# A change to a kernel

A Trainium2 kernel in raw Bass for eight cores. Each change is traced through the code before it is run; then its result is given, and at the end why.

## The inputs

The reference program's inputs, by name, type and shape, before any split over the cores:

~~~text
x: float32 [32, 128, 128]
ctx_1024: float32 [32, 120, 128]
itok_BxS2_0_2047: int32 [32, 120]
mask_SxS2_ik1: int32 [128, 120]
mask_1x1xSxS2_ik0: int32 [1, 1, 128, 120]
L0_xattn_Wq: float32 [128, 128]
L0_xattn_bq: float32 [128]
L0_xattn_Wk: float32 [128, 128]
L0_xattn_bk: float32 [128]
L0_xattn_Wv: float32 [128, 128]
L0_xattn_bv: float32 [128]
L0_xattn_Wp: float32 [128, 128]
L0_xattn_bp: float32 [128]
L0_ffn_fast_b: float32 [16, 16]
L0_ffn_w_fc: float32 [512, 128]
L0_ffn_w_proj: float32 [128, 512]
L0_ffn_u: float32 [512, 16]
L0_ffn_v: float32 [16, 128]
L0_ffn_gate: float32 []
L1_xattn_Wq: float32 [128, 128]
L1_xattn_Wk: float32 [128, 128]
L1_xattn_Wv: float32 [128, 128]
L1_ffn_Wg: float32 [128, 8]
L1_ffn_gamma: float32 [8, 128]
L1_ffn_beta: float32 [8, 128]
L1_ffn_W1: float32 [8, 128, 512]
L1_ffn_b1: float32 [8, 512]
L1_ffn_W2: float32 [8, 512, 128]
L1_ffn_b2: float32 [8, 128]
L2_xattn_Wq: float32 [8, 8]
L2_xattn_Wk: float32 [8, 8]
L2_xattn_Wv: float32 [8, 8]
L2_xattn_Wo: float32 [128, 128]
L2_xattn_bo: float32 [128]
L2_ffn_norm_g: float32 [128]
L2_ffn_norm_b: float32 [128]
L2_ffn_slot_g: float32 [128]
L2_ffn_slot_b: float32 [128]
L2_ffn_scale: float32 [1]
L2_ffn_slot_embeds: float32 [16, 64, 128]
L2_ffn_Wg: float32 [16, 128, 256]
L2_ffn_bg: float32 [16, 256]
L2_ffn_Wu: float32 [16, 128, 256]
L2_ffn_bu: float32 [16, 256]
L2_ffn_Wd: float32 [16, 256, 128]
L2_ffn_bd: float32 [16, 128]
L3_xattn_Wq: float32 [128, 128]
L3_xattn_bq: float32 [128]
L3_xattn_Wk: float32 [128, 128]
L3_xattn_bk: float32 [128]
L3_xattn_Wv: float32 [128, 128]
L3_xattn_bv: float32 [128]
L3_xattn_Wo: float32 [128, 128]
L3_xattn_bo: float32 [128]
L3_ffn_scale: float32 [128]
L3_ffn_centroids: float32 [8, 128]
L3_ffn_up_w: float32 [8, 128, 512]
L3_ffn_down_w: float32 [8, 256, 128]
~~~

## The kernel

This version passes the check below. Parts that the changes do not touch are left out, as marked.

~~~python
from contextlib import ExitStack
import numpy as np
import concourse.bass as bass
from concourse import mybir
F32 = mybir.dt.float32
BF16 = mybir.dt.bfloat16
F16 = mybir.dt.float16
I32 = mybir.dt.int32
ALU = mybir.AluOpType
ACT = mybir.ActivationFunctionType
AX = mybir.AxisListType
NCORES = 8
NBATCH, N, D = 32, 128, 128
S2 = 120
NB = NBATCH // NCORES
T = NB * N
H, HD = 16, 8
E1, F1 = 8, 512
E2, SL2, F2 = 16, 64, 256
NS = E2 * SL2
# ... lines 21 to 24 left out
WS = 16.0
# ... lines 26 to 33 left out
    at, out = 0, {}
# ... lines 35 to 39 left out
KEEP, N_KEEP = columns(rank=E1, selh=H, sel=E1, v1=D, wg1=E1, gamma=E1, beta=E1, b2=E1, b1=4 * E1, norm_g=1,
                       norm_b=1, slot_g=1, slot_b=1, scale3=1, bd=E2, cent=E3, bgu=4 * E2, bq3=1, bk3=1)
# ... lines 42 to 49 left out
per("a1", mv=9, rs=3, xn=3 * NB, xn_ps=3, xnt=3, xb=1, kv_ps=2, k=2, vv=1, kexp=1, kn=3, q_ps=1, q=3, exp=1, qk=3,
    kvs_ps=2, qt_ps=1, kvm=1, qt=1, num_ps=2, o=3, ot_ps=1, ot=1, proj_ps=1, x=2, h_ps=4, relu=4, sq=4, dn_ps=1,
    v1_ps=1, v1_sb=1, t_ps=1, t_sb=1, s_ps=1, nm=2, p=1, pt_ps=1, pt=1, pv_ps=1, done=1)
per("at", mv=3, rs=1, xn=NB, xn_ps=2, xnt=2, xb=1, q_ps=2, qh=2, ql=2, qx_ps=2 * NK, qe=NK // 2 + NK, qf=NK // 2, s1_ps=NB * NJ, mx=NB * (NJ + 1),
    mxt_ps=NB, nh=NB, nm=NB, s2_ps=UNITS, exp=2 * UNITS, etl=UNITS - LAST, etd=LAST, pv_ps=UNITS, on=2 * NB, ot_ps=3, ot=3, proj_ps=3, done=3)
per("mn", mv=4, rs=2, xh=NB, xh_ps=1)
per("my", xn=NB)
per("m1", xx=1, xn_ps=1, xht=2, xlo=1, sc_ps=1, top=22, e2=1, cw_ps=1, cwt=1, cb_ps=E1, cbc=E1, ring=4 * E1,
# ... lines 58 to 64 stand in the diff
CHUNK, PIECE = 2048, 512
SPLIT = 3 * E2 * F2 + 2 * E3 * F3 + E3 * F3
PIECES = SPLIT // PIECE
PREP = dict(
# ... lines 69 to 74 left out
            "ke3_ps", "ke3_ps", "ke3_ps", "ke3_ps", "v3_ps", "set_ps", "set_ps"))
def pieces(e, c):
    counts = {(i, j): 2 if j == 2 else 1 for i in range(1, E1 + 1) for j in range(4) if (i, j) > (1, 0)}
    first = sum(n for step, n in counts.items() if step < (e, c))
# ... lines 79 to 87 stand in the diff
    def v(name, k):
        return PER[name] * RUN.get(stage, {}).get(name[:2], 0) + k
    return v
def build(nc, t, out):
    ctx = ExitStack()
    with ctx:
# ... lines 94 to 97 left out
        sem = semaphores("", PER)
# ... lines 99 to 109 left out
        WG = sb("WG", [D, E2, F2])
        WU = sb("WU", [D, E2, F2])
# ... lines 112 to 116 left out
        SET = sb("SET", [D, NS])
# ... lines 118 to 143 left out
        BUS = sb("BUS", [128, 2 * E2])
# ... lines 145 to 148 left out
        SGB = sb("SGB", [D, 2])
# ... lines 150 to 154 left out
        ONB = sb("ONB", [2, 128], BF16)
# ... lines 156 to 158 left out
        X = sb("X", [128, NB, D])
# ... lines 160 to 162 left out
        VA = dict(a2=sb("VA2", [S2, NB, H, 2 * (HD + 1)], F16), a3=sb("VA3", [S2, NB, H, 2 * (HD + 1)], F16))
# ... lines 164 to 193 left out
        R2 = aa(1024, 2048, 4, T)
# ... lines 195 to 202 left out
        MHT = sb("MHT", [128, NB, D])
        CWT = sb("CWT", [2 * E1, T], F16)
# ... lines 205 to 210 left out
        CBC = ma(0, 2048, 4, T)
        HID = ma(4480, 2048, 4, T)
        YT = aa(0, 512)
        ACC = ma(6656, 512, NB, N)
        SLS = ma(0, 4096).bitcast(F16).rearrange("p (e a n) -> p e a n", e=E2, a=2)
        SLT = [m.rearrange("p (a n) -> p a n", a=2) for m in (ANT[:, :, :].rearrange("p b n -> p (b n)"), ma(6176, 512))]
        ES = ma(0, 8 * NB * (D + 1), 8, NB, D + 1)
# ... lines 218 to 230 stand in the diff
        MXH = SM4[:, 1, :].bitcast(BF16)[:, 0:NB]
        CWF = SMALL[:, 0:2].rearrange("p a b e -> p (a b e)").rearrange("p (b a) -> p b a", b=NB)
        CWH = SMALL[:, 2:3].rearrange("p a b e -> p (a b e)").bitcast(F16)[:, 0:NB * E1].rearrange("p (b a) -> p b a", b=NB)
        NM2 = sb("NM2", [128, 8, NB])
# ... lines 235 to 255 left out
        def piece(p):
# ... lines 257 to 263 left out
            dst = whole[:, n * p:n * p + n, :]
# ... lines 265 to 276 left out
        ABS = SET[:, :].rearrange("p (a f) -> p a f", a=2)
        HALF = aa(3584, 1024, 2, F0)
        SCL = [m[:, :, :].rearrange("p b n -> p (b n)") for m in (MH, MHT)]
# ... lines 280 to 290 left out
        def bank(k, lo=0, hi=512, rows=128):
            return PS[0:rows, k, lo:hi]
        def half4(k):
            return PS[:, k, 0:2 * N].rearrange("p (b n) -> p b n", b=2)
# ... lines 295 to 301 stand in the diff
        def _(pool):
            def rstd(v, fam, j=0):
                if fam == "mn":
                    pool.wait_ge(sem["mn_mv"], v("mn_mv", 3))
# ... lines 306 to 310 left out
            pool.memset(ONB[:, :], 1.0)
# ... lines 312 to 320 left out
            pool.tensor_tensor(X[:, :, :], X[:, :, :], BC[:, BP0, :].unsqueeze(1).to_broadcast([128, NB, D]),
                               ALU.add).then_inc(sem["a1_xb"], 1)
            def split(stage, src):
                high, low = (VA[stage][:, :, :, at:at + HD].rearrange("p b h d -> p (b h) d") for at in (0, HD + 1))
# ... lines 325 to 328 left out
                pool.tensor_tensor(low, src, high, ALU.subtract).then_inc(by(made), 1)
            pool.wait_ge(loaded["ct"], 16)
            pool.wait_ge(*ready("k2h"))
            pool.tensor_tensor(KHL["a2"][:, 1, :], CT[:, :, :].rearrange("p b n -> p (b n)"), KHL["a2"][:, 0, :],
                               ALU.subtract).then_inc(by("k2l"), 1)
# ... lines 334 to 336 left out
            def step(ins):
                own[0] += 1
                ins.then_inc(chain["pool"], 1)
                pool.wait_ge(chain["pool"], own[0])
# ... lines 341 to 347 left out
            w, half, scale = mid("pj"), HALF[:, 1, :], SCL[1]
# ... lines 349 to 352 left out
            pool.tensor_tensor(WPJ[:, :, :].rearrange("p c d -> p (c d)"), half, scale, ALU.mult).then_inc(by("wpj"), 1)
# ... lines 354 to 370 left out
            def attention(stage, bias):
# ... lines 372 to 374 left out
                pool.tensor_tensor(X[:, :, :], X[:, :, :], BC[:, bias, :].unsqueeze(1).to_broadcast([128, NB, D]),
                                   ALU.add).then_inc(sem["at_xb"], 1)
                for u in range(UNITS - LAST):
# ... lines 378 to 380 left out
                    pool.tensor_tensor(ETL[u % 3][0:S2], ET[u % 2][0:S2], ETH[u % 3][0:S2], ALU.subtract).then_inc(sem["at_etl"], 1)
            def m1():
# ... lines 383 to 386 left out
                for s in range(M1N):
                    if s == 3:
                        pool.wait_ge(sem["my_xn"], v("my_xn", NB))
                        pool.tensor_tensor(X[:, :, :], X[:, :, :], AN[:, :, :], ALU.add).then_inc(sem["m1_xx"], 1)
            def m2():
                v = turn("m2")
                rstd(v, "mn")
                for s in range(M2N):
# ... lines 395 to 401 left out
                    if j == 0 and 0 <= k < 8:
                        pool.wait_ge(sem["m2_high"], v("m2_high", k + 1))
                        dst = SLS[:, 2 * k:2 * k + 2, :, :]
                        pool.tensor_tensor(dst[:, :, 1, :], SLT[k % 2], dst[:, :, 0, :], ALU.subtract).then_inc(sem["m2_low"], 1)
                    e, j = divmod(s - M2E, 3)
                    n = 2 * e + j - 1
                    if j < 2 and 0 <= n < 2 * E2:
                        pool.wait_ge(sem["m2_high"], v("m2_high", 8 + n + 1))
                        dst = HTS[n // 2 % 2][:, n % 2, :, :]
                        pool.tensor_tensor(dst[:, 1, :], HT[n // 2 % 2][:, n % 2, :], dst[:, 0, :], ALU.subtract).then_inc(sem["m2_low"], 1)
            def m3():
                v = turn("m3")
                rstd(v, "mn")
                for s in range(M3N):
                    if s == 3:
                        pool.wait_ge(sem["my_xn"], v("my_xn", NB))
                        pool.tensor_tensor(X[:, :, :], X[:, :, :], AN[:, :, :], ALU.add).then_inc(sem["m3_xx"], 1)
                    n, j = divmod(s - 11, 2)
                    n -= 1
                    if j == 0 and 0 <= n < 2 * E3:
                        pool.wait_ge(sem["m3_high"], v("m3_high", n + 1))
                        pool.tensor_tensor(HMS[n % 4][:, 1, :], HM[n % 2], HMS[n % 4][:, 0, :], ALU.subtract).then_inc(sem["m3_low"], 1)
# ... lines 424 to 429 left out
        def _(act):
            def copy(dst, src, name):
                act.activation(dst, src, ACT.Copy).then_inc(sem[name], 1)
# ... lines 433 to 439 left out
            act.activation(kq, kq, ACT.Exp).then_inc(sem["a1_kexp"], 1)
# ... lines 441 to 449 left out
            act.activation(QK[:, 0, :, :], QK[:, 0, :, :], ACT.Exp).then_inc(sem["a1_exp"], 1)
# ... lines 451 to 454 left out
            act.activation(HALF[:, 1, :], SCL[1], ACT.Copy, scale=0.5).then_inc(by("half"), 1)
# ... lines 456 to 488 left out
            act.activation(AQT[:, :, :], bank4(1), ACT.Copy, scale=float(D) ** -0.5).then_inc(sem["a1_t_sb"], 1)
# ... lines 490 to 499 left out
            for k in range(2):
                act.wait_ge(*ready("set_ps", k + 1))
                act.activation(SET[:, 512 * k:512 * k + 512], bank(5 + k), ACT.Identity, bias=SGB[:, 1:2],
                               scale=SGB[:, 0:1]).then_inc(by("set"), 1)
            def attention(stage):
                v = turn(stage)
                def after(name, k=1):
                    act.wait_ge(sem["at_" + name], v("at_" + name, k))
# ... lines 508 to 532 left out
                for u in range(UNITS):
# ... lines 534 to 537 left out
                    act.activation(ET[u % 2][0:S2].rearrange("p (a h) n -> p a (h n)", a=2), src, ACT.Exp,
                                   scale=float(HD) ** -0.5).then_inc(sem["at_exp"], 1)
# ... lines 540 to 543 left out
                    act.activation(ETH[u % 3][0:S2].rearrange("p (a h) n -> p a (h n)", a=2), src, ACT.Exp,
                                   scale=float(HD) ** -0.5).then_inc(sem["at_exp"], 1)
# ... lines 546 to 551 left out
            def m1():
                v = turn("m1")
                for s in range(M1N):
# ... lines 555 to 559 left out
                    if s >= 11:
# ... lines 561 to 572 left out
                        for p in pieces(e, c):
# ... lines 574 to 576 left out
                            act.activation(high_half, src, ACT.Copy, scale=WS).then_inc(by("wh"), 1)
                        if (e, c) == (1, 0):
                            act.wait_ge(sem["m1_top"], v("m1_top", 14))
                            act.activation(SM4[:, 3, :], SM4[:, 2, :], ACT.Exp).then_inc(sem["m1_e2"], 1)
                        if (e, c) == (2, 0):
                            act.wait_ge(sem["m1_cw_ps"], v("m1_cw_ps", 1))
                            copy(CWT[:, :], bank(3, 0, T, 2 * E1), "m1_cwt")
                        for k in range(E1):
                            if (e, c) == (max(k, 2), min(k + 1, 3)):
# ... lines 586 to 588 left out
                                copy(CBC[:, k % 4, :], bank(1 + k % 3), "m1_cbc")
            def m2():
                v = turn("m2")
                def after(name, k=1):
                    act.wait_ge(sem["m2_" + name], v("m2_" + name, k))
                for s in range(M2N):
                    if s == 0:
                        act.wait_ge(sem["mn_xh_ps"], v("mn_xh_ps", 1))
                        act.activation(MHT[:, :, :], bank4(0), ACT.Identity, bias=vec("norm_b"),
                                       scale=vec("norm_g")).then_inc(sem["m2_xpt"], 1)
                    e, j = divmod(s - M2E, 3)
                    n = 2 * e + j - 1
                    if j < 2 and 0 <= n < 2 * E2:
                        after("ht", n + 1)
                        if n >= 4:
                            after("dn_ps", n // 2 - 1)
                        act.activation(HTS[n // 2 % 2][:, n % 2, 0, :], HT[n // 2 % 2][:, n % 2, :], ACT.Copy).then_inc(sem["m2_high"], 1)
                    if 0 <= e < E2 and j < 2:
# ... lines 607 to 613 stand in the diff
                        after("dn_ps", f + 1)
                        if f >= 4:
                            after("es_ps", f // 2 - 1)
                        act.activation(EO[f // 2 % 2][:, :, SL2 * (f % 2):SL2 * (f % 2) + SL2],
                                       bank(6, 0, 256).rearrange("p (b s) -> p b s", b=NB), ACT.Identity, scale=WS ** -2,
                                       bias=vec("bd", f)).then_inc(sem["m2_eo"], 1)
                    if j == 1 and e % 2 == 0 and 4 <= e <= E2 + 2:
# ... lines 621 to 623 left out
                        copy(ES[:, k, :, 0:D], bank4(7), "m2_es")
                    k, j = divmod(s - 2, 2)
                    if j == 0 and 0 <= k < 8:
                        after("mx", k + 1)
                        if k >= 5:
                            after("pd_ps", k - 4)
                        for b in range(NB):
                            last = act.activation(ED[k % 5][:, b, :], bank(LOGITS[k % 4], 128 * b, 128 * b + 128), ACT.Exp,
                                                  bias=NM2[:, k, b:b + 1], accum_out=ZZ2[:, k, b:b + 1])
                        last.then_inc(sem["m2_ex"], 1)
                    k, j = divmod(s - 7, 2)
                    if j == 0 and 0 <= k < 8:
                        after("pd_ps", k + 1)
                        if k >= 2:
                            after("sl_ps", k - 1)
                        copy(PD[k % 2][:, :, :], bank4(TURNED), "m2_pd")
                    k, j = divmod(s - 11, 2)
# ... lines 641 to 660 stand in the diff
                for s in range(M3N):
                    if s == 4:
                        act.wait_ge(sem["mn_xh_ps"], v("mn_xh_ps", 1))
                        act.activation(MHT[:, :, :], bank4(1), ACT.Copy, scale=vec("scale3")).then_inc(sem["m3_xpt"], 1)
                        act.activation(SQT[:, :, :], bank4(1), ACT.Square, scale=vec("scale3")).then_inc(sem["m3_xpt"], 1)
                        act.activation(MHS[:, 0, :], bank(1), ACT.Copy, scale=vec("scale3")).then_inc(sem["m3_xpt"], 1)
                    if s == 8:
                        act.wait_ge(sem["m3_oh_ps"], v("m3_oh_ps", 1))
                        copy(OHT[0:E3, :], bank(3, 0, T, E3), "m3_oht")
                    e, j = divmod(s - 11, 4)
                    if 0 <= e < E3 and j % 2 == 0:
# ... lines 672 to 675 left out
                        act.activation(SG[n % 2], bank(UPS[2 * n % 5]), ACT.Tanh, scale=0.5 / WS).then_inc(sem["m3_silu"], 1)
                    n, j = divmod(s - 11, 2)
# ... lines 678 to 683 left out
                    if s == M3N - 3:
                        act.wait_ge(sem["m3_dn_ps"], v("m3_dn_ps", 2 * E3))
                        act.activation(YT3[:, :, :], bank4(4), ACT.Copy, scale=0.5 * WS ** -2).then_inc(sem["m3_yt"], 1)
# ... lines 687 to 692 left out
        def _(dve):
            own = [0]
            def step(ins):
                own[0] += 1
                ins.then_inc(chain["vector"], 1)
                dve.wait_ge(chain["vector"], own[0])
            def stats(v, fam, j, x, eps=None, begun=False):
# ... lines 700 to 709 left out
                if fam == "mn":
                    dve.tensor_scalar(MF[:, 0, :], AMV[:, :, 1], 1.0 + eps, eps * LN_EPS, ALU.mult,
                                      ALU.add).then_inc(sem["mn_mv"], 1)
                dve.tensor_scalar(AVE[:, :], AMV[:, :, 1], LN_EPS, None, ALU.add).then_inc(sem[f"{fam}_mv"], 1)
# ... lines 714 to 718 left out
            def low(k):
                dve.wait_ge(*ready("w1h", k + 1))
                half = slice(E1 // 2 * k, E1 // 2 * k + E1 // 2)
                dve.tensor_tensor(W1S[:, half, F1:2 * F1], W1G, W1S[:, half, 0:F1], ALU.subtract).then_inc(by("w1l"), 1)
            def a1():
                v = turn("a1")
                x = X
                def after(name, k=1):
                    dve.wait_ge(sem["a1_" + name], k)
# ... lines 728 to 735 left out
                dve.tensor_tensor(kq, bank4(3, 128, S2), BC[0:S2, BK0, :].unsqueeze(1).to_broadcast([S2, NB, D]),
                                  ALU.add).then_inc(sem["a1_k"], 1)
                after("k", 1)
                step(dve.tensor_reduce(high, heads, AX.X, ALU.max))
                dve.tensor_tensor(heads, heads, high.unsqueeze(2).to_broadcast([S2, 64, HD]), ALU.subtract).then_inc(sem["a1_k"], 1)
                after("kv_ps", 2)
                dve.wait_ge(*ready("ones"))
                dve.tensor_tensor(VV[0:S2, :, 0:D], bank4(0, 128, S2), BC[0:S2, BV0, :].unsqueeze(1).to_broadcast([S2, NB, D]),
                                  ALU.add).then_inc(sem["a1_vv"], 1)
# ... lines 745 to 747 left out
                dve.tensor_tensor(q, bank4(2), BC[:, BQ0, :].unsqueeze(1).to_broadcast([128, NB, D]), ALU.add).then_inc(sem["a1_q"], 1)
                after("q", 1)
                dve.tensor_reduce(QKM[:, 0:64], qheads, AX.X, ALU.max).then_inc(sem["a1_q"], 1)
                after("q", 2)
                dve.tensor_tensor(qheads, qheads, QKM[:, 0:64].unsqueeze(2).to_broadcast([128, 64, HD]),
                                  ALU.subtract).then_inc(sem["a1_q"], 1)
                after("kexp")
                dve.tensor_reduce(total, heads, AX.X, ALU.add).then_inc(sem["a1_kn"], 1)
# ... lines 756 to 758 left out
                dve.tensor_reduce(QKS[:, 0:64], qheads, AX.X, ALU.add).then_inc(sem["a1_qk"], 1)
# ... lines 760 to 802 left out
                dve.tensor_tensor(OO[:, :, :], OO[:, :, :], QK[:, 0, :, :], ALU.add).then_inc(sem["a1_o"], 1)
# ... lines 804 to 808 left out
                dve.scalar_tensor_tensor(WFC[:, :], bank(7), GATE, ABS[:, 0, :], ALU.mult, ALU.add).then_inc(by("wfc"), 1)
# ... lines 810 to 813 left out
                dve.tensor_tensor(x[:, :, :], bank4(3), x[:, :, :], ALU.add).then_inc(sem["a1_x"], 1)
# ... lines 815 to 825 left out
                dve.tensor_scalar(SRS, SMV[:, :, 1], LN_EPS, None, ALU.add).then_inc(by("slot_mv"), 1)
# ... lines 827 to 841 left out
                dve.scalar_tensor_tensor(KHL["a3"][:, 1, :], bank(7, 0, NB * S2), vec("bk3"), KHL["a3"][:, 0, :], ALU.add,
                                         ALU.subtract).then_inc(by("k3l"), 1)
# ... lines 844 to 848 left out
                dve.tensor_tensor(x[:, :, :], bank4(1), x[:, :, :], ALU.add).then_inc(sem["a1_x"], 1)
# ... lines 850 to 856 left out
                dve.tensor_tensor(SS[:, :, :], bank4(3, S2), MB1[:, :].unsqueeze(1).to_broadcast([128, NB, S2]),
                                  ALU.add).then_inc(sem["a1_nm"], 1)
                after("nm", 1)
                dve.tensor_reduce(NM1[:, :], SS[:, :, :], AX.X, ALU.max, negate=True).then_inc(sem["a1_nm"], 1)
                low(0)
                dve.wait_ge(*ready("v3_ps"))
                dve.tensor_tensor(V32[0:S2], bank4(4, D, S2), BC[0:S2, BV3, :].unsqueeze(1).to_broadcast([S2, NB, D]),
                                  ALU.add).then_inc(by("v3"), 1)
# ... lines 865 to 871 left out
            def attention(stage, prev):
                v = turn(stage)
                x = X
                def after(name, k=1):
                    dve.wait_ge(sem["at_" + name], v("at_" + name, k))
# ... lines 877 to 879 left out
                for h in range(2):
                    after("qh", h + 1)
                    at = slice(2 * N * h, 2 * N * h + 2 * N)
                    if stage == "a2":
                        dve.tensor_tensor(QHL[:, 1, at], bank((1, 7)[h], 0, 2 * N), QHL[:, 0, at], ALU.subtract).then_inc(sem["at_ql"], 1)
                    else:
                        dve.scalar_tensor_tensor(QHL[:, 1, at], bank((1, 7)[h], 0, 2 * N), vec("bq3"), QHL[:, 0, at], ALU.add,
                                                 ALU.subtract).then_inc(sem["at_ql"], 1)
# ... lines 888 to 897 left out
                def highest(b, r):
                    for i in (2 * r, 2 * r + 1):
                        j, n = ORDER[i], NJ * b + i
                        after("s1_ps", n + 1)
                        dve.tensor_reduce(MX[:, b, NK * j:NK * j + NK], bank(n % 2 + (6 if (b, r) == (0, 1) else 0), 0, NK * S2).rearrange("p (h k) -> p h k", h=NK),
                                          AX.X, ALU.max, negate=True).then_inc(sem["at_mx"], 1)
                highest(0, 0)
                for b in range(NB):
# ... lines 906 to 912 left out
                    dve.scalar_tensor_tensor(NMX[:, b, :], HI[:, b % 2, :], NEGL[:, :], bank(6, 0, N), ALU.mult,
                                             ALU.add).then_inc(sem["at_nm"], 1)
# ... lines 915 to 918 left out
                for u in range(UNITS - LAST, UNITS):
                    after("exp", 2 * u + 2)
                    after("pv_ps", u - 2)
                    dve.tensor_tensor(ETL[u % 3][0:S2], ET[u % 2][0:S2], ETH[u % 3][0:S2], ALU.subtract).then_inc(sem["at_etd"], 1)
# ... lines 923 to 926 left out
                dve.tensor_tensor(x[:, 0:2, :], half4(1), x[:, 0:2, :], ALU.add).then_inc(sem["at_done"], 1)
# ... lines 928 to 931 left out
                for b, k in ((2, 3), (3, 0)):
                    after("proj_ps", b)
                    dve.tensor_tensor(x[:, b, :], bank(k, 0, N), x[:, b, :], ALU.add).then_inc(sem["at_done"], 1)
# ... lines 935 to 949 left out
            def m1():
                v = turn("m1")
                x = X
                def after(name, k=1):
                    dve.wait_ge(sem["m1_" + name], v("m1_" + name, k))
# ... lines 955 to 957 left out
                for s in range(M1N):
                    head(s, v, x, 1e-6, "a1_done")
                    if s == 4:
                        after("xht", 1)
                        flat = MHT[:, :, :].rearrange("p b n -> p (b n)").bitcast(F16)
                        dve.tensor_tensor(flat[:, T:2 * T], bank(1), flat[:, 0:T], ALU.subtract).then_inc(sem["m1_xlo"], 1)
# ... lines 964 to 982 left out
                    if s == 8:
# ... lines 984 to 992 left out
                        dve.tensor_tensor(CWF[:, :, E1:2 * E1], SMALL[:, 12], CWH, ALU.subtract).then_inc(sem["m1_top"], 1)
                    if s == 9:
                        low(1)
                    for p in pieces(*divmod(s - 11, 4)):
                        dve.wait_ge(*ready("wh", p + 1))
                        src, high_half, low_half = piece(p)
                        dve.scalar_tensor_tensor(low_half, src, WS, high_half, ALU.mult, ALU.subtract).then_inc(by("wl"), 1)
                    if s >= 11 + 7 and (s - 11) % 4 == 3:
# ... lines 1001 to 1005 left out
                        dst = ACC[:, :, :].rearrange("p b n -> p (b n)") if e == 0 else YT[:, :]
                        dve.scalar_tensor_tensor(dst, bank((4, 0)[e % 2]), vec("b2", e), CBC[:, e % 4, :],
                                                 ALU.add, ALU.mult).then_inc(sem["m1_t"], 1)
                        if e:
                            after("t", e + 1)
                            dve.tensor_tensor(ACC[:, :, :].rearrange("p b n -> p (b n)"), ACC[:, :, :].rearrange("p b n -> p (b n)"),
                                              YT[:, :], ALU.add).then_inc(sem["m1_acc"], 1)
                    if s == M1N - 1:
                        after("y_ps")
                        after("xx")
                        dve.tensor_tensor(x[:, :, :], bank4(5), x[:, :, :], ALU.add).then_inc(sem["m1_done"], 1)
            def m2():
                v = turn("m2")
                x = X
                def after(name, k=1):
                    dve.wait_ge(sem["m2_" + name], v("m2_" + name, k))
                for s in (0, 2):
                    head(s, v, x, LN_EPS, None, alone=False)
                for s in range(M2N):
# ... lines 1025 to 1033 stand in the diff
                        after("lt_ps", k + 1)
# ... lines 1035 to 1043 stand in the diff
                        dve.reciprocal(RZ2[:, k, :], ZZ2[:, k, :]).then_inc(sem["m2_rz"], 1)
                    k, j = divmod(s - 9, 2)
                    if j == 0 and 0 <= k < 8:
                        after("sl_ps", k + 1)
                        if k >= 2:
                            after("low", k - 1)
# ... lines 1050 to 1068 stand in the diff
                step(last)
                for b in range(NB):
                    at = (D + 1) * (b % 2)
                    last = dve.scalar_tensor_tensor(x[:, b, :], bank(2 + b // 2, at, at + D), NR2[:, b:b + 1],
                                                    x[:, b, :], ALU.mult, ALU.add)
                last.then_inc(sem["m2_done"], 1)
            def m3():
                v = turn("m3")
                x = X
                def after(name, k=1):
                    dve.wait_ge(sem["m3_" + name], v("m3_" + name, k))
# ... lines 1080 to 1082 left out
                for s in range(M3N):
                    head(s, v, x, 1e-6, None)
                    if s == 6:
                        after("ds_ps")
                        link(dve.tensor_tensor(SMALL[:, 0], bank(2, 0, NB * E3).rearrange("p (b e) -> p b e", b=NB),
                                               CSB[:, :].unsqueeze(1).to_broadcast([128, NB, E3]), ALU.add), 1)
                        link(dve.tensor_reduce(SM4[:, 0, :], SMALL[:, 0], AX.X, ALU.min), 2)
# ... lines 1090 to 1097 left out
                        dve.tensor_tensor(MHS[:, 1, :], MHT[:, :, :].rearrange("p b n -> p (b n)"), MHS[:, 0, :],
                                          ALU.subtract).then_inc(sem["m3_top"], 1)
                    for e in range(E3):
                        if s == max(10, 11 + 4 * e - 4):
# ... lines 1102 to 1105 left out
                            dve.tensor_tensor(XM[e % 2], MHS, bank(e % 2).unsqueeze(1).to_broadcast([128, 2, T]), ALU.mult).then_inc(sem["m3_xm"], 1)
                    e, j = divmod(s - 11, 4)
                    if 0 <= e < E3 and j % 2 == 0:
# ... lines 1109 to 1115 left out
                        dve.scalar_tensor_tensor(HM[n % 2], bank(UPS[(2 * n + 1) % 5]), 1.0 / WS, SG[n % 2], ALU.mult, ALU.mult).then_inc(sem["m3_hm"], 1)
                    if s == M3N - 1:
                        after("y_ps")
                        after("xx")
                        dve.tensor_tensor(x[:, :, :], bank4(5), x[:, :, :], ALU.add).then_inc(sem["m3_out"], 1)
# ... lines 1121 to 1127 left out
        def _(pe):
# ... lines 1129 to 1142 left out
            def warm(k, n):
                for _ in range(n):
                    mm(bank(k), SELX[:, SEL_QH, 0, :], SELX[:, SEL_QH, :, :], start=True, stop=True)
            def thrice(dst, w, cols, at, src, start, stop):
                mm(dst, w[:, at:at + 128], src[:, 0, :], start=start, stop=False)
                mm(dst, w[:, at:at + 128], src[:, 1, :], start=False, stop=False)
                return mm(dst, w[:, cols + at:cols + at + 128], src[:, 0, :], start=False, stop=stop)
            def a1():
                def after(name, k=1):
                    pe.wait_ge(sem["a1_" + name], k)
# ... lines 1153 to 1166 left out
                def keys(stage, k):
                    dst = bank(KEY_BANKS[stage][k], 0, NB * S2)
                    mm(dst, SELX[:, SEL_KH, k, :], KHL[stage][:, 0, :], start=True, stop=False)
                    mm(dst, SELX[:, SEL_KL, k, :], KHL[stage][:, 1, :], start=False, stop=True).then_inc(by(f"ke{stage[1]}_ps"), 1)
# ... lines 1171 to 1269 left out
                for k, done in enumerate((3, 4)):
                    pe.wait_ge(*ready("ke2", done))
# ... lines 1272 to 1277 left out
                for k, done in enumerate((1, 2)):
                    pe.wait_ge(*ready("ke3", done))
# ... lines 1280 to 1295 left out
                def after(name, k=1):
                    pe.wait_ge(sem["at_" + name], v("at_" + name, k))
# ... lines 1298 to 1432 left out
            def m1():
                v = turn("m1")
                def after(name, k=1):
                    pe.wait_ge(sem["m1_" + name], v("m1_" + name, k))
                for s in range(M1N):
# ... lines 1438 to 1458 left out
                    if s >= 11:
                        e, c = divmod(s - 11, 4)
                        if e < E1:
# ... lines 1462 to 1468 left out
                            high, low = (W1S[:, e, F1 * l + 128 * c:F1 * l + 128 * c + 128] for l in range(2))
                            mm(bank(5 + n % 3), high, flat[:, 0:T], start=True, stop=False)
                            mm(bank(5 + n % 3), high, flat[:, T:2 * T], start=False, stop=False)
                            mm(bank(5 + n % 3), low, flat[:, 0:T], start=False, stop=True).then_inc(sem["m1_up_ps"], 1)
# ... lines 1473 to 1492 left out
                        flip(5, ACC).then_inc(sem["m1_y_ps"], 1)
            def m2():
                v = turn("m2")
                def after(name, k=1):
# ... lines 1497 to 1503 stand in the diff
                    k, j = divmod(s, 2)
                    if j == 0 and k < 8:
                        if k >= 4:
                            after("ex", k - 3)
                            after("mx", k - 3)
                        mm(bank(LOGITS[k % 4]), SET[:, 128 * k:128 * k + 128], MHT[:, :, :], start=True,
                           stop=True).then_inc(sem["m2_lt_ps"], 1)
                    k, j = divmod(s - 7, 2)
                    if j == 0 and 0 <= k < 8:
                        after("ed", k + 1)
                        if k:
                            after("pd", k)
                        flip(TURNED, ED[k % 5]).then_inc(sem["m2_pd_ps"], 1)
                    k, j = divmod(s - 9, 2)
                    if j == 0 and 0 <= k < 8:
                        after("pd", k + 1)
                        if k >= 2:
                            after("sl", k - 1)
# ... lines 1522 to 1524 left out
                    e, j = divmod(s - M2E, 3)
                    if 2 <= e <= E2 + 1 and j == 0:
                        f = e - 2
                        after("low", 8 + 2 * f + 2)
                        if f:
                            after("eo", f)
                        for c in range(2):
                            last = thrice(bank(6, 0, 256), WDS[:, f, :], F2, 128 * c, HTS[f % 2][:, c, :, :], c == 0, c == 1)
                        last.then_inc(sem["m2_dn_ps"], 1)
                    if s == M2E:
# ... lines 1535 to 1548 stand in the diff
                        after("eo", 2 * k + 2)
                        if k:
                            after("es", k)
                        flip(7, EO[k % 2]).then_inc(sem["m2_es_ps"], 1)
                    if s == M2X:
                        after("mx", 8)
                        flip(5, MXS).then_inc(sem["m2_turn_ps"], 1)
                    if s == M2X + 2:
                        after("less", 3)
# ... lines 1558 to 1575 stand in the diff
                            after("ctt", 8)
                            for b in range(NB):
                                at = (D + 1) * (b % 2)
                                last = mm(bank(2 + b // 2, at, at + D + 1), CTT[:, k, b, :], ES[:, k, b, :],
                                          start=(k == 0 and b % 2 == 0), stop=(k == 7 and b % 2 == 1))
                            last.then_inc(sem["m2_cm_ps"], 1)
            def m3():
                v = turn("m3")
                OHT = CWT.bitcast(BF16)
                def after(name, k=1):
                    pe.wait_ge(sem["m3_" + name], v("m3_" + name, k))
                def mask(e):
                    mm(bank(e % 2), IDB[0:E3, e:e + 1].to_broadcast([E3, 128]), OHT[0:E3, :], start=True,
                       stop=True).then_inc(sem["m3_mk_ps"], 1)
                for s in range(M3N):
# ... lines 1591 to 1597 stand in the diff
                        for b in range(NB):
                            dst = bank(2, E3 * b, E3 * b + E3)
                            mm(dst, MHT[:, b, :], CM2[:, :], start=True, stop=False)
                            last = mm(dst, SQT[:, b, :], ONE[:, 0:E3], start=False, stop=True)
                        last.then_inc(sem["m3_ds_ps"], 1)
                    if s == 7:
                        warm(6, 6)
# ... lines 1605 to 1610 left out
                    if s == 10:
                        for e in range(2):
                            mask(e)
                        warm(6, 5)
# ... lines 1615 to 1617 left out
                    e, j = divmod(s - 11, 4)
# ... lines 1619 to 1645 left out
        def _(sp):
            def load(name, dst):
                sp.dma_start(dst, t[name]).then_inc(loaded[name], 16)
# ... lines 1649 to 1667 left out
            sp.dma_start(out, X[:, :, :]).then_inc(sem["m3_stored"], 16)
# ... lines 1669 to 1675 left out
        for name, (at, n) in place.items():
# ... lines 1677 to 1730 left out
~~~

## The check

Each version is built for the chip and then run in the instruction-level simulator with its race detector on. The run must end, and the outputs must be finite and agree with the reference within bounds. A version can fail by a data race, a semaphore race, a deadlock, NaN or inf, wrong values, a read of memory that it has not written, or a refusal by the build. The simulator fills memory that was never written with NaN and refuses most reads of bytes that still belong to an earlier tile. The race detector takes semaphore waits and drains, with what follows from them, as order. Queue order serves between TensorE's matmuls and transposes, except in the row-tile case below; on another engine it does not order a compute instruction's write after an earlier compute instruction's read, whatever the distance. It also counts as data races, when nothing orders them, two engines on one PSUM bank and 32-partition quadrant, reads included; two matmuls from different row tiles of one tiling mode into one bank and quadrant; and two Pool instructions in which different Q7 cores both read or both write the same 16 partitions, the cores being counted from each operand's start partition. A wait on an engine's compute instruction covers its earlier compute instructions. Most reads of SBUF or PSUM bytes last written under another tensor's name are refused, padding included.

## Change 1, to the kernel above

~~~diff
--- before.py
+++ after.py
@@ -58,7 +58,7 @@
     up_ps=4 * E1, dn_ps=4 * E1, t=E1, acc=E1 - 1, y_ps=1, done=1)
 per("m2", xpt=1, lt_ps=8, ex=8, rz=8, ed=8, pd_ps=8, pd=8, sl_ps=8, sl=8,
     gu_ps=2 * E2, gelu=2 * E2, ht=2 * E2, high=8 + 2 * E2, low=8 + 2 * E2, dn_ps=E2, eo=E2, es_ps=8, es=8,
-    mx=8, turn_ps=2, less=7, nmt=2, l_ps=5, ctt=8, cm_ps=8, done=1)
+    mx=8, turn_ps=2, less=11, nmt=1, l_ps=1, ctt=8, cm_ps=8, done=1)
 per("m3", xx=1, xpt=3, ds_ps=1, top=7, oh_ps=1, oht=1, mk_ps=E3, xm=E3, up_ps=2 * E3,
     silu=2 * E3, sg=2 * E3, hm=2 * E3, high=2 * E3, low=2 * E3, dn_ps=2 * E3, yt=1, y_ps=1, out=1, stored=1)
 RUN = dict(a2=dict(at=0), a3=dict(at=1), m1=dict(mn=0, my=0), m2=dict(mn=1), m3=dict(mn=2, my=1))
@@ -79,9 +79,9 @@
     return range(min(first, PIECES), min(first + counts.get((e, c), 0), PIECES))
 M3LAG = 3
 M1N = 11 + 4 * (E1 + 1) + 2
-M2X = 17
+M2X = 16
 M2C = M2X + 4
-M2E = M2C + 8
+M2E = M2C + 6
 M2N = M2E + 3 * (E2 + 3) + 2
 M3N = 11 + 4 * E3 + 2 * M3LAG + 1
 def turn(stage):
@@ -218,13 +218,12 @@
         ED = [ma(4128 + 512 * i, 512, NB, N) for i in range(4)] + [AN]
         PD = [AQT, aa(4096, 512, NB, N)]
         GL = [m.rearrange("p (j n) -> p j n", j=2) for m in (ma(4128, 512), AN[:, :, :].rearrange("p b n -> p (b n)"))]
-        GU = ((4, 5), (0, 1))
+        GU = ((2, 3),) + ((0, 1), (4, 5)) * (E2 // 2)
         HT = [m.rearrange("p (j n) -> p j n", j=2) for m in (ma(6688, 512), ANT[:, :, :].rearrange("p b n -> p (b n)"))]
         HTS = [ma(4640 + 512 * i, 512).bitcast(F16).rearrange("p (j a n) -> p j a n", j=2, a=2) for i in range(2)]
         EO = [ma(5664 + 512 * i, 512, NB, 2 * SL2) for i in range(2)]
         MXS = ma(6688, 512, NB, N)
         NMT = ma(6688, 256).bitcast(BF16)
-        NMB = ED[4]
         CTT = aa(0, 4096, 8, NB * N).rearrange("p k (b n) -> p k b n", b=NB)
         HLF = SMALL[:, 0:1].rearrange("p a b e -> p (a b e)")[:, 0:2 * NB].rearrange("p (b a) -> p b a", b=NB)
         MX4 = SM4[:, 0, :]
@@ -295,7 +294,7 @@
         def bank4(k, n=128, rows=128):
             return PS[0:rows, k, 0:4 * n].rearrange("p (b n) -> p b n", b=4)
         LOGITS, TURNED, SLOTS = (0, 1, 4, 7), 2, (3, 6)
-        OVER_SLOTS = (6, 7, 4, 5, 2, 3, 0, 1)
+        OVER_SLOTS = (4, 5, 6, 7, 0, 1, 2, 3)
         KEY_BANKS = dict(a2=(5, 4, 5, 4), a3=(5, 4, 5, 4))
         block = ctx.enter_context(nc.Block())
         @block.gpsimd
@@ -607,7 +606,7 @@
                         after("gu_ps", 2 * e + j + 1)
                         if e >= 2:
                             after("ht", 2 * (e - 2) + j + 1)
-                        act.activation(GL[e % 2][:, j, :], bank(GU[e % 2][j], 0, 256), ACT.Gelu, scale=1.0 / WS,
+                        act.activation(GL[e % 2][:, j, :], bank(GU[e][j], 0, 256), ACT.Gelu, scale=1.0 / WS,
                                        bias=vec("bgu", 2 * e + j)).then_inc(sem["m2_gelu"], 1)
                     if 2 <= e <= E2 + 1 and j == 0:
                         f = e - 2
@@ -641,20 +640,15 @@
                     if j == 0 and 0 <= k < 8:
                         after("sl", k + 1)
                         act.activation(SLS[:, 2 * k:2 * k + 2, 0, :], SLT[k % 2], ACT.Copy).then_inc(sem["m2_high"], 1)
-                    if s == M2X + 3:
+                    if s == M2X + 2:
                         after("turn_ps", 2)
                         copy(NMT[0:2, 0:T], bank(5, 0, T, 2), "m2_nmt")
-                    if 0 <= s - M2C < 8:
-                        k = OVER_SLOTS[s - M2C]
-                        if s == M2C:
-                            after("l_ps")
-                            after("pd_ps", 5)
-                            copy(NMB[:, :, :], bank4(5), "m2_nmt")
-                        if k < 4:
-                            after("l_ps", s - M2C - 2)
-                        else:
-                            after("less", 3 + s - M2C + 1)
-                        act.activation(CTT[:, k, :, :], bank4(LOGITS[k % 4]) if k < 4 else CTT[:, k, :, :], ACT.Exp).then_inc(sem["m2_ctt"], 1)
+                    i, j = divmod(s - M2C, 2)
+                    if j == 0 and 0 <= i < 3:
+                        for n in ((0, 1), (2, 3), (4, 5, 6, 7))[i]:
+                            k = OVER_SLOTS[n]
+                            after("less", 3 + n + 1)
+                            act.activation(CTT[:, k, :, :], CTT[:, k, :, :], ACT.Exp).then_inc(sem["m2_ctt"], 1)
             def m3():
                 v = turn("m3")
                 OHT = CWT.bitcast(BF16)
@@ -1025,9 +1019,11 @@
                     e, j = divmod(s - M2E, 3)
                     if 0 <= e < E2 and j < 2:
                         after("gelu", 2 * e + j + 1)
+                        if e == 1:
+                            after("low", 8)
                         if e >= 2:
                             after("low", 8 + 2 * (e - 2) + j + 1)
-                        dve.scalar_tensor_tensor(HT[e % 2][:, j, :], bank(GU[e % 2][j], 256, 512), BUS[:, 2 * e + j:2 * e + j + 1],
+                        dve.scalar_tensor_tensor(HT[e % 2][:, j, :], bank(GU[e][j], 256, 512), BUS[:, 2 * e + j:2 * e + j + 1],
                                                  GL[e % 2][:, j, :], ALU.add, ALU.mult).then_inc(sem["m2_ht"], 1)
                     k, j = divmod(s - 1, 2)
                     if j == 0 and 0 <= k < 8:
@@ -1035,9 +1031,19 @@
                         if k:
                             after("mx", k)
                         dve.tensor_reduce(NM2[:, k, :], bank4(LOGITS[k % 4]), AX.X, ALU.max, negate=True)
-                        last = dve.tensor_copy(MXS[:, :, :], bank4(0)) if k == 0 else \
+                        if 2 <= k < 5:
+                            step(dve.tensor_tensor(MXS[:, :, :], CTT[:, k - 1, :, :], CTT[:, 0, :, :] if k == 2 else MXS[:, :, :], ALU.max))
+                        last = dve.tensor_copy(CTT[:, k, :, :], bank4(LOGITS[k])) if k < 4 else \
                             dve.tensor_tensor(MXS[:, :, :], bank4(LOGITS[k % 4]), MXS[:, :, :], ALU.max)
                         last.then_inc(sem["m2_mx"], 1)
+                    if s == M2X:
+                        after("turn_ps", 1)
+                        dve.tensor_reduce(MX4, bank4(5), AX.X, ALU.max, negate=True).then_inc(sem["m2_less"], 1)
+                        after("less", 1)
+                        dve.tensor_tensor(MXH, MX4, MX4, ALU.max).then_inc(sem["m2_less"], 1)
+                        after("less", 2)
+                        dve.tensor_tensor(HLF[:, :, 0], MXH, MXH, ALU.max)
+                        dve.tensor_tensor(HLF[:, :, 1], MX4, MXH, ALU.subtract).then_inc(sem["m2_less"], 1)
                     k, j = divmod(s - 3, 2)
                     if j == 0 and 0 <= k < 8:
                         after("ex", k + 1)
@@ -1050,19 +1056,13 @@
                         dve.tensor_scalar(SLT[k % 2].rearrange("p a (b s) -> p b a s", b=NB),
                                           bank4(SLOTS[k % 2]).rearrange("p b (a s) -> p b a s", a=2), vec("norm_g"), vec("norm_b"),
                                           ALU.mult, ALU.add).then_inc(sem["m2_sl"], 1)
-                    if s == M2X + 1:
-                        after("turn_ps", 1)
-                        dve.tensor_reduce(MX4, bank4(5), AX.X, ALU.max, negate=True).then_inc(sem["m2_less"], 1)
-                        after("less", 1)
-                        dve.tensor_copy(MXH, MX4).then_inc(sem["m2_less"], 1)
-                        after("less", 2)
-                        dve.tensor_copy(HLF[:, :, 0], MXH)
-                        dve.tensor_tensor(HLF[:, :, 1], MX4, MXH, ALU.subtract).then_inc(sem["m2_less"], 1)
                     if 0 <= s - M2C < 4:
-                        if s == M2C:
-                            after("nmt", 2)
-                        k = OVER_SLOTS[s - M2C]
-                        dve.tensor_tensor(CTT[:, k, :, :], bank4(LOGITS[k % 4]), NMB[:, :, :], ALU.add).then_inc(sem["m2_less"], 1)
+                        after("l_ps", 1)
+                        after("ex", 8)
+                        for n in (2 * (s - M2C), 2 * (s - M2C) + 1):
+                            k = OVER_SLOTS[n]
+                            dve.tensor_tensor(CTT[:, k, :, :], bank4(LOGITS[k % 4]) if k >= 4 else CTT[:, k, :, :], bank4(5),
+                                              ALU.add).then_inc(sem["m2_less"], 1)
                 after("cm_ps", 8)
                 for h in range(2):
                     last = dve.reciprocal(NR2[:, 2 * h:2 * h + 2], PS[:, 2 + h, 0:2 * (D + 1)].rearrange("p (b n) -> p b n", b=2)[:, :, D])
@@ -1497,7 +1497,7 @@
                     pe.wait_ge(sem["m2_" + name], v("m2_" + name, k))
                 for s in range(M2N):
                     if s == 0:
-                        warm(5, 9)
+                        warm(5, 4)
                         turned(0, MH, "mn_xh", v("mn_xh", 1)).then_inc(sem["mn_xh_ps"], 1)
                         pe.wait_ge(*ready("set", 2))
                         after("xpt")
@@ -1535,14 +1535,18 @@
                         pe.wait_ge(*ready("wl", PIECES))
                     if 0 <= e < E2 and j < 2:
                         if e == 0 and j == 0:
-                            after("low", 8)
-                            after("ctt", 5)
+                            after("pd", 8)
+                            after("sl", 7)
+                        if e % 2 == 0 and j == 0:
+                            after("low", e // 2 + 1)
                         if e == 1:
-                            after("ctt", 8)
+                            after("less", 5)
+                        if e == 2:
+                            after("less", 11)
                         if e >= 2:
                             after("ht", 2 * (e - 2) + j + 1)
                         for i, w in enumerate((WGS, WUS)):
-                            last = thrice(bank(GU[e % 2][j], 256 * i, 256 * i + 256), w[:, e, :], F2, 128 * j, SLS[:, e, :, :], True, True)
+                            last = thrice(bank(GU[e][j], 256 * i, 256 * i + 256), w[:, e, :], F2, 128 * j, SLS[:, e, :, :], True, True)
                         last.then_inc(sem["m2_gu_ps"], 1)
                     if j == 1 and e % 2 == 0 and 4 <= e <= E2 + 2:
                         k = (e - 4) // 2
@@ -1558,18 +1562,9 @@
                         for b in range(NB):
                             last = pe.transpose(bank(5, 128 * b, 128 * b + 128, 2), HLF[:, b, :], IDN)
                         last.then_inc(sem["m2_turn_ps"], 1)
-                    i = s - M2C
-                    if 0 <= i < 8:
-                        k = OVER_SLOTS[i]
-                        dst = bank(LOGITS[k % 4])
-                        if i == 0:
-                            after("nmt")
-                            mm(bank(5), ONB[:, :], NMT[0:2, 0:T], start=True, stop=True).then_inc(sem["m2_l_ps"], 1)
-                            after("ex", 8)
-                        if k < 4:
-                            after("less", 3 + i - 3)
-                            mm(dst, SET[:, 128 * k:128 * k + 128], MHT[:, :, :], start=True, stop=False)
-                            mm(dst, ONB[:, :], NMT[0:2, 0:T], start=False, stop=True).then_inc(sem["m2_l_ps"], 1)
+                    if s == M2C:
+                        after("nmt")
+                        mm(bank(5), ONB[:, :], NMT[0:2, 0:T], start=True, stop=True).then_inc(sem["m2_l_ps"], 1)
                     for k in range(8):
                         if s == M2E + 6 * k + 16:
                             after("es", k + 1)
@@ -1591,7 +1586,7 @@
                     if s == 5:
                         pe.wait_ge(*ready("cents", 1))
                     if s == 3:
-                        warm(5, 9)
+                        warm(5, 5)
                         turned(1, MH, "mn_xh", v("mn_xh", 1)).then_inc(sem["mn_xh_ps"], 1)
                     if s == 5:
                         after("xpt", 2)
~~~

### Trace

1. The diff, in order.
 - Counts: `less=11`, `nmt=1`, `l_ps=1`.
 - Schedule: `M2X`=16, `M2C`=20, `M2E`=26.
 - `GU` becomes 17 bank pairs: e=0 (2,3), odd e (0,1), even e≥2 (4,5). `NMB` goes.
 - `OVER_SLOTS` is (4,5,6,7,0,1,2,3).
 - ScalarE: new `GU` index; `NMT` copy at s=18; no `NMB` copy; eight Exps at s=20, 22, 24.
 - VectorE: a `low` wait at e=1; logits 0..3 copied to `CTT`; running maximum from k=2; `less` block moved to s=16; eight adds at s=20..23, reading `bank4(5)`.
 - TensorE: warm counts 4 and 5; new waits before `GU` matmuls; second logits matmuls removed, one `l_ps` matmul kept.

2. Semaphore totals. `less`: 3 at s=16, plus 2 × 4 adds = 11. `nmt`: one copy. `l_ps`: one matmul. `ctt`: 2+2+4=8. `mx`: one per k, 8, since the `step` instructions use the chain semaphore. `turn_ps`: still 2. All match the table.

3. Running maximum. k=0 and k=1 write `CTT[0]` and `CTT[1]`. At k=2, `mx` 2 is awaited, then `MXS`=max(`CTT[1]`,`CTT[0]`), then `CTT[2]` is copied. k=3 folds `CTT[2]`. k=4 folds `CTT[3]`, waits through `step`, then folds bank 0. k=5..7 fold banks 1, 4, 7. All eight enter. Each in-place write follows a wait on its predecessor, so no queue-order reliance remains.

4. Does writing `CTT` from s=1 land on live bytes? `CTT` is `aa(0, 4096)`; `PD[1]` begins at 4096. `YT`, `aa(0, 512)`, is last read by the m1 `ACC` add; its `acc` precedes `y_ps`, which VectorE awaits before `m1_done`. The printed users are closed. `SLS` and `ES` lie in `ma`.

5. The `less` block. TensorE flips `MXS` into bank 5 after `mx` 8 (k=7 is at s=15). VectorE at s=16 waits `turn_ps` 1, reduces, waits 1, forms `MXH`, waits 2, fills both `HLF` halves. TensorE at s=18 waits `less` 3; ScalarE at s=18 waits `turn_ps` 2 and writes `NMT` over `MXS`, whose read ended before `turn_ps` 1. TensorE at s=20 waits `nmt` before overwriting bank 5. No loop arises: TensorE at s=17 needs `ed` 6 (Pool s=13), `pd` 5 (ScalarE s=15) and `sl` 3 (VectorE s=13).

6. The adds, run by hand.
 - s=20: k=4 and 5. s=21: k=6 and 7. s=22: k=0 and 1. s=23: k=2 and 3.
 - `after("l_ps", 1)` covers bank 5. `after("ex", 8)` covers ScalarE's reads of the logits. Banks 0, 1, 4 and 7 still hold k=4..7, because the last logits matmul is at s=14 and the rebuild is gone.
 - For k<4 the operands are `CTT[:, k, :, :]` in SBUF and `bank4(5)` in PSUM, one PSUM tensor.
 - For k≥4 the operands are `bank4(LOGITS[k % 4])` and `bank4(5)`, both `PS`. The removed code read `NMB`, an SBUF copy of bank 5, as the second operand.
 - Is that legal on VectorE? The Trainium skill's "PSUM — Partial Sum Buffer" says a VectorE instruction may take at most one PSUM tensor input; given two, trn2 reads the second as zeros without an error. Pointer scalars are exempt, but `bank4(5)` is a full tensor.
 - So `CTT[4..7]` hold the plain logits, while `CTT[0..3]` hold logits minus the maximum.

7. Consequence. ScalarE applies Exp to all eight and the `CTT`/`ES` matmuls sum numerator and denominator over k. `NR2` is the reciprocal of that mixed sum. A common shift would cancel; a shift on half the slots does not. Slots 4..7 are weighted by a factor exp(max) per row too much. The values stay finite unless logits pass Exp's range, so the result is a wrong combine added to `x`.

8. ScalarE Exps. s=20 waits `less` 4 and 5; s=22 waits 6 and 7; s=24 waits 8..11. VectorE issues the last at s=23 after `sl` k=7, needing `sl_ps` 8 (TensorE s=23, needing `pd` 8 from ScalarE s=21) and `low` 6, which follows `high` 6 at ScalarE s=21. All sources lie before the waiter, so no deadlock.

9. `GU` banks. e=0 writes 2 and 3: `pd` 8 closes `TURNED`, `sl` 7 closes bank 3 (k=6). e=1 writes 0 and 1 after `less` 5, the adds of k=4 and 5. e=2 writes 4 and 5 after `less` 11, the final bank 5 read. e=3 reuses 0 and 1 after `ht` 3 and 4, each following its `gelu`. The `m2_cm_ps` matmuls on 2 and 3 start at e=5, after `ht` 1 and 2. No bank conflict is visible.

10. `SLS` and overlays. Even e waits `low` e/2+1: e=0 takes 1, e=14 takes 8; odd e shares its pair. `HT[1]` overlays `SLT[0]`, closed by `low` 8 at e=1. `HT[0]` overlays `NMT`, closed by `l_ps` 1. `GL` and `HTS` overlay `ED`, closed by ScalarE's own `pd_ps` 8 at s=21, which also covers the dropped `pd_ps` 5 wait.

11. Does the smaller `M2E` reorder `high` or `low`? ScalarE's last slot `high` is at s=25 and the first `HTS` one at s=27: order kept. Pool's divisor for slots is in left-out lines; its block precedes the `HTS` block inside the loop. That line is not guessed at.

12. Warm counts only shorten dummy matmuls to bank 5; before m3, `low` for f=14 implies `ht` 30, so e=14's reads there are over.

13. Weighing. Ordering, counts and banks close on the printed lines. The two-PSUM adds for k=4..7 are met on every schedule. The skill names silent zeros rather than a refusal, so wrong values are forecast, with a builder refusal next. Doubt remains over whether the simulator models the zero read; if it does not, nothing else found would stop the kernel.

Verdict before the run: it gives wrong values (chance of passing: 42 in 100).

### Result

The version was refused by the build.

~~~text
AssertionError: tensor_tensor: in0 and in1 cannot both be in PSUM; an instruction reads at most one non-scalar input from PSUM (copy one to SBUF first)
  line 1723, in kernel: build(nc, aps, out)
  line 686, in build: @block.vector
  line 1124, in _: m2()
  line 1064, in m2: dve.tensor_tensor(CTT[:, k, :, :], bank4(LOGITS[k % 4]) if k >= 4 else CTT[:, k, :, :], bank4(5),
~~~

## Trying a fix

Step 6 found this fault: `in0` is `bank4(LOGITS[k % 4])` and `in1` is `bank4(5)`, both in `PS`, for k=4..7. A repair supplies an SBUF copy of bank 5; restored `NMB` serves, provided `GL[1]`, also on `AN`, waits for `less` 7.

~~~diff
--- before.py
+++ after.py
@@ -59,5 +59,5 @@
 per("m2", xpt=1, lt_ps=8, ex=8, rz=8, ed=8, pd_ps=8, pd=8, sl_ps=8, sl=8,
     gu_ps=2 * E2, gelu=2 * E2, ht=2 * E2, high=8 + 2 * E2, low=8 + 2 * E2, dn_ps=E2, eo=E2, es_ps=8, es=8,
-    mx=8, turn_ps=2, less=11, nmt=1, l_ps=1, ctt=8, cm_ps=8, done=1)
+    mx=8, turn_ps=2, less=11, nmt=2, l_ps=1, ctt=8, cm_ps=8, done=1)
 per("m3", xx=1, xpt=3, ds_ps=1, top=7, oh_ps=1, oht=1, mk_ps=E3, xm=E3, up_ps=2 * E3,
     silu=2 * E3, sg=2 * E3, hm=2 * E3, high=2 * E3, low=2 * E3, dn_ps=2 * E3, yt=1, y_ps=1, out=1, stored=1)
@@ -225,4 +225,5 @@
         MXS = ma(6688, 512, NB, N)
         NMT = ma(6688, 256).bitcast(BF16)
+        NMB = ED[4]
         CTT = aa(0, 4096, 8, NB * N).rearrange("p k (b n) -> p k b n", b=NB)
         HLF = SMALL[:, 0:1].rearrange("p a b e -> p (a b e)")[:, 0:2 * NB].rearrange("p (b a) -> p b a", b=NB)
@@ -644,4 +645,8 @@
                         after("turn_ps", 2)
                         copy(NMT[0:2, 0:T], bank(5, 0, T, 2), "m2_nmt")
+                    if s == M2C:
+                        after("l_ps")
+                        after("pd_ps", 5)
+                        copy(NMB[:, :, :], bank4(5), "m2_nmt")
                     i, j = divmod(s - M2C, 2)
                     if j == 0 and 0 <= i < 3:
@@ -1059,8 +1064,10 @@
                     if 0 <= s - M2C < 4:
                         after("l_ps", 1)
+                        after("nmt", 2)
                         after("ex", 8)
                         for n in (2 * (s - M2C), 2 * (s - M2C) + 1):
                             k = OVER_SLOTS[n]
-                            dve.tensor_tensor(CTT[:, k, :, :], bank4(LOGITS[k % 4]) if k >= 4 else CTT[:, k, :, :], bank4(5),
+                            dve.tensor_tensor(CTT[:, k, :, :], bank4(LOGITS[k % 4]) if k >= 4 else CTT[:, k, :, :],
+                                              NMB[:, :, :] if k >= 4 else bank4(5),
                                               ALU.add).then_inc(sem["m2_less"], 1)
                 after("cm_ps", 8)
@@ -1541,5 +1548,5 @@
                             after("low", e // 2 + 1)
                         if e == 1:
-                            after("less", 5)
+                            after("less", 7)
                         if e == 2:
                             after("less", 11)
~~~

Every add now has at most one PSUM input. ScalarE copies bank 5 after `l_ps`, and `nmt` 2 orders the copy before VectorE reads that bank or `NMB`. `less` 7 puts the `NMB` reads before `GL[1]` through `gu_ps`. The `nmt` total becomes 2, and the waits form no loop. The remaining risk is a fault that the refusal hid, such as early `CTT` writes over bytes with left-out users or the left-out Pool schedule. Chance of passing: 80 in 100.

The patched version passed the check.

The run confirms the restored `NMB` path as a whole; no hunk was tested alone, and the patched version was not run on a chip. The patch cures the fault but over-orders: the raise from `less` 5 to `less` 7 at e=1 is not needed, since ScalarE already waits for `less` 11 at s=24, before it writes `GL[1]`. It gives up the removal of `NMB`. Copying logits 4..7 into `CTT` first would also leave each add one PSUM input, but it was not run.

## Why change 1 failed

A VectorE instruction may take at most one non-scalar input from PSUM. The rule comes from the build's message, and the Trainium skill's PSUM page states the same limit. Before the change, `NMB[:, :, :]`, an SBUF copy of bank 5, was the second operand of these adds, so that each had one PSUM input.

On a chip. The build refuses this version, so no program exists and nothing reaches a chip.

The trace in hindsight. Step 6 found the cause and cited the one-input limit. The error is in step 13: "The skill names silent zeros rather than a refusal, so wrong values are forecast". It put a builder refusal only second, as if an operand pair which the skill describes as silently misread would pass the builder. The skill's sentence concerns the chip's behaviour and does not show that the builder accepts the pair. Since the check builds each version first and lists a refusal by the build as a failure, a forbidden static operand pair could fail there before any value existed. The placement of both operands is visible in the printed call.

The plain logits in `CTT[4..7]` at the end of step 6 and the weights of step 7 were therefore never computed. The totals in step 2 that the patch leaves alone, 11 `less`, 1 `l_ps`, 8 `ctt`, 8 `mx` and 2 `turn_ps`, hold in the patched version, which passed. The trace named no second fault.

To carry over. When a change drops an SBUF copy and feeds VectorE straight from PSUM, check where every non-scalar input of the instruction lies. If two are in PSUM, forecast a refusal by the build ahead of the wrong values that the skill describes.
